# A change to a kernel

A Trainium2 kernel in raw Bass. Each change is traced through the code before it is run; then its result is given, and at the end why.

## The inputs

From the reference program:

~~~python
kernel_name = 'mk_gnn_resnorm_d4_gnn_r32_ba1c04'
~~~

The reference program's inputs, by name, type and shape:

~~~text
x: float32 [3125, 16]
src: int32 [103125]
dst: int32 [103125]
edge_attr_16: float32 [103125, 16]
edge_attr_4: float32 [103125, 4]
edge_type_8: int32 [103125]
edge_type_90: int32 [103125]
edge_weight1: float32 [103125, 1]
node_vec1: float32 [3125, 1]
L0_gnn_eps1: float32 []
L0_gnn_w1a: float32 [16, 16]
L0_gnn_b1a: float32 [16]
L0_gnn_w1b: float32 [16, 16]
L0_gnn_b1b: float32 [16]
L0_gnn_eps2: float32 []
L0_gnn_w2a: float32 [16, 16]
L0_gnn_b2a: float32 [16]
L0_gnn_w2b: float32 [16, 16]
L0_gnn_b2b: float32 [16]
L1_gnn_emb_w: float32 [16, 128]
L1_gnn_emb_b: float32 [128]
L1_gnn_edge_w1: float32 [4, 260, 128]
L1_gnn_edge_b1: float32 [4, 128]
L1_gnn_edge_w2: float32 [4, 128, 128]
L1_gnn_edge_b2: float32 [4, 128]
L1_gnn_node_w1: float32 [4, 256, 128]
L1_gnn_node_b1: float32 [4, 128]
L1_gnn_node_w2: float32 [4, 128, 128]
L1_gnn_node_b2: float32 [4, 128]
L1_gnn_out_w: float32 [128, 16]
L1_gnn_out_b: float32 [16]
L2_gnn_Ws: float32 [16, 16]
L2_gnn_Wa: float32 [1, 48]
L2_gnn_weight: float32 [30, 16, 16]
L2_gnn_w_comp: float32 [90, 30]
L3_gnn_W1: float32 [8, 16, 32]
L3_gnn_root1: float32 [16, 32]
L3_gnn_b1: float32 [32]
L3_gnn_W2: float32 [8, 32, 16]
L3_gnn_root2: float32 [32, 16]
L3_gnn_b2: float32 [16]
~~~

## The kernel

This version passes the check below. Parts that the changes do not touch are left out, as marked.

~~~python
from contextlib import ExitStack
import concourse.bass as bass
from concourse import mybir
from concourse.bass import IndirectOffsetOnAxis
F32 = mybir.dt.float32
I32 = mybir.dt.int32
BF16 = mybir.dt.bfloat16
ALU = mybir.AluOpType
ACT = mybir.ActivationFunctionType
AX = mybir.AxisListType
P = 128
N, FIN = 3125, 16
E = 103125
NB = -(-N // P)
NP = NB * P
G = 4
GE = G * P
U = 4
NT = -(-(E + NB * (P - 1)) // (P * 24)) * 24
NT2 = -(-(E + NB * (P - 1)) // (P * G * U)) * G * U
NG = NT2 // G
K = NG // U
M3 = 3
U3 = 8
MG = M3 - 1
# ... lines 26 to 31 stand in the diff
T = -(-E // (P * 8)) * 8
FULL = E // T
TAIL = E - FULL * T
W = 8
HID, L = 128, 4
NREL, NBAS, NTYPE = 90, 30, 8
J = 4
Q = T // J
KS = 32
# ... lines 41 to 50 left out
def gnn_kernel(nc, a, out):
    with ExitStack() as ctx:
        def sb(name, shape, dt=F32, st=None):
            return (st or ctx).enter_context(nc.sbuf_tensor(name, shape, dt))
        def dram(name, shape, dt=F32):
            return nc.dram_tensor(name, shape, dt, kind="Internal").ap()
        def sem(name):
            return ctx.enter_context(nc.semaphore(name))
# ... lines 59 to 65 left out
        class Signal:
            def __init__(self, name):
                self.sem, self.n = sem(name), 0
            def base(self, adds):
                at = self.n
                self.n += adds
                return at
        v_chain, a_chain, p_chain = Chain("v_chain"), Chain("a_chain"), Chain("p_chain")
        sp_dma, pool_dma, act_dma = Chain("sp_dma"), Chain("pool_dma"), Chain("act_dma")
        to_pe, from_pe = Signal("vector_to_pe"), Signal("pe_to_vector")
        to_act, from_act = Signal("vector_to_act"), Signal("act_to_vector")
# ... lines 77 to 81 left out
        rows_36 = dram("rows_by_turn_3", [NT, 36 * P], BF16)
        place_p = dram("place_by_turn", [NT, P], BF16)
        near_p = dram("near_by_turn", [NT, 2 * P], BF16)
# ... lines 85 to 90 left out
        p_tab = dram("p_tab", [NP, 3 * HID], BF16)
        q_tab = dram("q_tab", [NP, HID])
# ... lines 93 to 104 left out
        nothing = sb("nothing", [P, 512], BF16)
        a_rows = sb("a_rows", [P, 2, FIN])
        a_cols = sb("a_cols", [FIN, 3])
        ps = ctx.enter_context(nc.psum_tensor("ps", [P, 8 * 512], F32))
        banks = [ps[:, 512 * i:512 * (i + 1)] for i in range(8)]
        def by_edge(dst, src, lo=0, hi=T):
            pairs, full16 = [], FULL // 16 * 16
            for p0, p1 in ((0, full16), (full16, FULL)):
                v = src[p0 * T:p1 * T]
                v = v.rearrange("(p t) -> p t", t=T) if len(src.shape) == 1 else v.rearrange("(p t) k -> p t k", t=T)
                pairs.append((dst[p0:p1], v[:, lo:hi]))
            n = min(hi, TAIL) - lo
# ... lines 117 to 122 left out
        with ExitStack() as st:
# ... lines 124 to 127 left out
            b_pe, b_fpe = to_pe.base(1), from_pe.base(1)
            s_init, s_wsa = sem("s_init"), sem("s_wsa")
            with nc.Block() as block:
                @block.gpsimd
                def _(pool):
                    p_chain(pool, pool.memset(ident[:, :], 0.0))
                    p_chain(pool, pool.affine_select(out=ident[:, :], in_=ident[:, :], compare_op=ALU.not_equal,
                                                     fill=1.0, base=0, pattern=[[-1, P]], channel_multiplier=1))
                    kw = dict(allow_small_or_imprecise_dtypes=True)
                    p_chain(pool, pool.iota(iota_row[:, :], [[1, P]], base=0, channel_multiplier=0, **kw))
                    p_chain(pool, pool.iota(iota_p[:, :], [[0, 1]], base=0, channel_multiplier=1, **kw))
                    p_chain(pool, pool.iota(iota8[:, :], [[1, NTYPE]], base=0, channel_multiplier=0, **kw))
# ... lines 140 to 174 left out
        before = sb("before", [P, P])
# ... lines 176 to 179 left out
        with ExitStack() as st:
# ... lines 181 to 186 left out
            with ExitStack() as sa:
# ... lines 188 to 205 left out
                TQ = T // 4
                with nc.Block() as block:
                    @block.gpsimd
                    def _(pool):
# ... lines 210 to 212 left out
                        p_chain(pool, pool.iota(s_row[:, :], [[0, J], [1, KS]], base=0, channel_multiplier=0, **kw))
                        p_chain(pool, pool.iota(j_row[:, :], [[1, J], [0, KS]], base=0, channel_multiplier=0, **kw))
                        p_chain(pool, pool.memset(tri[:, :], 1.0))
                        p_chain(pool, pool.affine_select(out=tri[:, :], in_=tri[:, :], compare_op=ALU.is_gt, fill=0.0,
                                                         base=0, pattern=[[1, P]], channel_multiplier=-1))
                        pool.iota(iota_dump[:, :], [[1, T]], base=P * NT, channel_multiplier=0, **kw).then_inc(s_rows, 1)
                        for k, q in ((0, 2), (1, 0)):
                            lo, hi = q * TQ, (q + 1) * TQ
                            pool.wait_ge(s_times, k + 1)
                            for m in (8, 4, 2):
                                p_chain(pool, pool.tensor_tensor(ea16[:, lo:hi, 0:m], ea16[:, lo:hi, 0:m], ea16[:, lo:hi, m:2 * m], ALU.add))
                            p_chain(pool, pool.tensor_tensor(rec[:, lo:hi, 7], ea16[:, lo:hi, 0], ea16[:, lo:hi, 1], ALU.add))
# ... lines 225 to 236 left out
                    def _(act):
# ... lines 238 to 247 left out
                        act.activation(rec[:, :, 1], dstt[:, :], ACT.Copy).then_inc(s_pack, 1)
                        act.wait_ge(s_ew, 2 * 3 * 16)
                        act.activation(rec[:, :, 2], ew[:, :], ACT.Copy).then_inc(s_pack, 1)
                        act.activation(rec[:, :, 3:7], ea4[:, :, :], ACT.Copy).then_inc(s_pack, 1)
                        for q in (2, 0, 3, 1):
                            lo, hi = q * TQ, (q + 1) * TQ
                            act.wait_ge(s_ea[q], 16 * len(by_edge(ea16, a["edge_attr_16"], lo, hi)))
                            for f in range(FIN):
                                m = act.activation(ea16[:, lo:hi, f], ea16[:, lo:hi, f], ACT.Copy, scale=a_rows[:, 0, f:f + 1])
# ... lines 257 to 259 left out
                    def _(dve):
# ... lines 261 to 285 left out
                        for j in range(J):
                            dve.tensor_tensor(ohs[:, :, j, :], iota_b[:, None, :].to_broadcast([P, Q, KS]),
                                              sbf[:, j * Q:(j + 1) * Q][:, :, None].to_broadcast([P, Q, KS]), ALU.is_equal)
# ... lines 289 to 294 left out
                        for k, q in ((2, 3), (3, 1)):
                            lo, hi = q * TQ, (q + 1) * TQ
                            dve.wait_ge(s_times, k + 1)
                            v_chain(dve, dve.tensor_reduce(rec[:, lo:hi, 7], ea16[:, lo:hi, :], AX.X, ALU.add))
# ... lines 299 to 342 left out
            with nc.Block() as block:
# ... lines 344 to 435 left out
                def _(act):
                    for b in range(len(CB)):
                        act.wait_ge(s_cnt, b + 1)
                        for j in (2, 3):
                            d, v = count_of(b, j)
                            act.activation(d, v, ACT.Copy).then_inc(s_eva, 1)
                    def step(b, h):
# ... lines 443 to 450 left out
                        act.activation(ohtb[:, h, :], got, ACT.Copy).then_inc(r_cp, 1)
                    act.wait_ge(g_mm, 1)
                    act.activation(gg[:, :, :], banks[4][0:NREL, 0:256].rearrange("r (i o) -> r i o", i=16), ACT.Copy).then_inc(g_cp, 1)
# ... lines 454 to 460 left out
                def _(dve):
# ... lines 462 to 479 left out
                    dve.tensor_tensor(cnt[:, :], upto_in[:, :, Q - 1], upto_ex[:, :, 0], ALU.subtract).then_inc(s_sum, 1)
# ... lines 481 to 509 left out
                    def place(b, h, i):
# ... lines 511 to 526 left out
                        dve.tensor_tensor(rpos[:, h, :].rearrange("p (q j) -> p q j", j=J), posf[:, :].rearrange("p (q j) -> p q j", j=J),
                                          dump[:, :].rearrange("p (j q) -> p q j", j=J)[:, bass.ds(2 * b, 2), :], ALU.add).then_inc(ring_ready, 1)
# ... lines 529 to 581 left out
        with ExitStack() as st:
# ... lines 583 to 628 left out
            with nc.Block() as block:
                @block.gpsimd
                def _(pool):
                    kw = dict(allow_small_or_imprecise_dtypes=True)
                    pool.iota(iota_k[:, :], [[1, NB * NB]], base=0, channel_multiplier=0, **kw).then_inc(b_const, 1)
                    pool.iota(iota_t[:, :], [[1, NT]], base=0, channel_multiplier=0, **kw).then_inc(b_const, 1)
                    pool.iota(iv[:, :], [[1, IC]], base=0, channel_multiplier=IC, **kw).then_inc(b_const, 1)
                    pool.iota(tcol[:, :], [[C8, 8]], base=0, channel_multiplier=1, **kw).then_inc(b_const, 1)
                    pool.iota(at_row[:, :], [[0, 1]], base=0, channel_multiplier=G, **kw).then_inc(b_const, 1)
# ... lines 638 to 640 left out
                def _(sp):
# ... lines 642 to 645 left out
                    sp.dma_start(cum_row[:, :], bucket_rows[0:1, :].to_broadcast([P, NB * NB])).then_inc(b_rows, 16)
                    sp.dma_start(v_row[:, :], bucket_rows[1:2, :].to_broadcast([P, NB * NB])).then_inc(b_rows, 16)
                    sp.wait_ge(b_meet, 1)
                    sp_dma(sp, sp.dma_start(meet_rows.rearrange("r (p c) -> p r c", p=P), meet[:, :, :]), 16)
                    sp.dma_start(t_row[:, :], meet_rows[0:1, 0:NIN].to_broadcast([P, NIN])).then_inc(b_tm, 16)
                    sp.dma_start(d_row[:, :], meet_rows[1:2, 0:NIN].to_broadcast([P, NIN])).then_inc(b_tm, 16)
# ... lines 652 to 707 left out
                def _(dve):
# ... lines 709 to 748 left out
                    dve.scalar_tensor_tensor(meet[:, 1, :], mf[:, 1, :], float(P), mf[:, 2, :], ALU.mult, ALU.subtract).then_inc(b_meet, 1)
# ... lines 750 to 778 left out
                    dve.tensor_tensor(dhi[:, :], lt[:, :, 1], dlo[:, :], ALU.subtract).then_inc(b_dec, 1)
# ... lines 780 to 790 left out
                    for g in range(3):
                        dve.wait_ge(b_dt, 2 * g + 2)
                        dve.tensor_tensor(dst_i[:, g * ID:(g + 1) * ID], banks[5][:, 0:ID], d_row[:, g * ID:(g + 1) * ID], ALU.subtract).then_inc(b_dtc, 1)
# ... lines 794 to 806 left out
            low, high, single, tot, rank, mine_a, rank_b, mine_b, u_, pos, pos_a, pos_b, tmp_a, tmp_b, other, pair = (cf[0:C8, i, :] for i in range(16))
# ... lines 808 to 811 left out
            with nc.Block() as block:
                @block.gpsimd
                def _(pool):
                    kw = dict(allow_small_or_imprecise_dtypes=True)
                    pool.iota(iota_n[:, :], [[1, NT]], base=0, channel_multiplier=0, **kw).then_inc(c_const, 1)
                    pool.memset(one1[:, :], 1.0).then_inc(c_const, 1)
                    pool.wait_ge(c_pos, 1)
                    for c in range(8):
                        at = IndirectOffsetOnAxis(ap=ci[0:C8, 2, c:c + 1], axis=0)
                        pool.indirect_dma_start(place_p, at, turned[0:C8, 0, c, :], None).then_inc(c_out, 16)
                    pool.wait_ge(c_near, 2)
                    for c in range(8):
                        at = IndirectOffsetOnAxis(ap=ci[0:C8, 2, c:c + 1], axis=0)
                        pool.indirect_dma_start(near_p, at, near2[0:C8, c, :, :].rearrange("t k p -> t (k p)"), None).then_inc(c_out, 16)
# ... lines 826 to 831 left out
                def _(sp):
                    sp.wait_ge(c_out, 16 * 24)
                    for q in range(3):
                        sp.dma_start(rows_36[:, 12 * P * q:12 * P * (q + 1)], rows_p[:, :]).then_inc(c_three, 16)
                @block.scalar
                def _(act):
                    rows = rowbuf[0:C8, :, :, :].rearrange("t k c p -> t c k p")
                    act.activation(ea12[0:C8, :, 0, :, :], rows, ACT.Copy).then_inc(c_ea, 1)
                    act.wait_ge(c_free, 1)
                    act.activation(ea12[0:C8, :, 1, :, :], rows, ACT.Copy).then_inc(c_ea, 1)
                    act.wait_ge(c_free, 2)
                    act.activation(ea12[0:C8, :, 2, :, :], rows, ACT.Copy).then_inc(c_ea, 1)
# ... lines 844 to 875 left out
                def _(dve):
# ... lines 877 to 943 left out
                    for q in range(2):
                        dve.wait_ge(c_ea, q + 1)
                        dve.tensor_tensor(rows, rows, ea12[0:C8, :, q, :, :], ALU.subtract).then_inc(c_free, 1)
# ... lines 947 to 996 left out
        def edge_pass(mode, table, wide, width):
            masked = mode in ("third", "fourth")
            fourth, third = mode == "fourth", mode == "third"
            M = 4 if masked else 8
# ... lines 1001 to 1015 left out
            with ExitStack() as st:
                from_at = sb(f"from_at{turn}", [1, NIN], I32, st)
                to_at = sb(f"to_at{turn}", [1, NIN], I32, st)
                places = sb(f"places_i{turn}", [P, U, M * P], BF16, st)
# ... lines 1020 to 1024 left out
                with nc.Block() as block:
                    @block.sync
                    def _(sp):
                        sp.dma_start(from_at[:, :], meet_at[(1 if fourth else 0):(2 if fourth else 1), 0:NIN]).then_inc(i_at, 16)
                        sp.dma_start(to_at[:, :], meet_at[(3 if masked else 2):(4 if masked else 3), 0:NIN]).then_inc(i_at, 16)
                        def fetch(k, h):
# ... lines 1031 to 1033 left out
                            sp.dma_start(places[:, h, :], place_i[0:1, bass.ds(n * M * P, M * P)].to_broadcast([P, M * P])).then_inc(i_pl[h], 16)
# ... lines 1035 to 1090 left out
                    def _(act):
                        act.wait_ge(i_at, 32 * (turn + 1))
                        def take(k, h):
# ... lines 1094 to 1097 left out
                            act.activation(rhs[:, h, :, 0:48], got_at(h).rearrange("p (j f) -> p j f", j=M), ACT.Copy).then_inc(i_rhs, 1)
# ... lines 1099 to 1119 left out
                    def _(dve):
                        def build(k, h):
# ... lines 1122 to 1128 left out
                            if mode != "second":
                                o8 = oh8[:, h, :, :] if masked else rhs[:, h, :, 48:56]
                                dve.tensor_tensor(o8, iota8[:, None, :].to_broadcast([P, M, NTYPE]),
                                                  typ_i[:, bass.ds(n * M, M)][:, :, None].to_broadcast([P, M, NTYPE]), ALU.is_equal)
                            dve.tensor_tensor(ohi[:, h, :, :], iota_row[:, None, :].to_broadcast([P, M, P]),
                                              dst_i[:, bass.ds(n * M, M)][:, :, None].to_broadcast([P, M, P]), ALU.is_equal).then_inc(i_oh, 1)
                        def mask(k, h):
# ... lines 1136 to 1139 left out
                            o8 = oh8[:, h, :, :, None].to_broadcast([P, M, NTYPE, f])
                            got = (got_at(h).rearrange("p (j f) -> p j f", j=M)[:, :, None, :].to_broadcast([P, M, NTYPE, f]) if third else
# ... lines 1142 to 1152 left out
        def split(dve, parts, src, tmp_):
            hi, mid, lo = parts
            v_chain(dve, dve.tensor_copy(hi, src))
            v_chain(dve, dve.tensor_tensor(tmp_, src, hi, ALU.subtract))
            v_chain(dve, dve.tensor_copy(mid, tmp_))
            v_chain(dve, dve.tensor_tensor(tmp_, tmp_, mid, ALU.subtract))
# ... lines 1159 to 1166 left out
        def message_pass(xT, wr, yb):
            b_mm, b_cp = from_pe.base(NB * 3), to_pe.base(NB * 3)
# ... lines 1169 to 1172 left out
            with ExitStack() as st:
# ... lines 1174 to 1180 left out
                with nc.Block() as block:
# ... lines 1182 to 1208 left out
                    def _(pe):
# ... lines 1210 to 1219 left out
                        def sums(k, h):
# ... lines 1221 to 1225 left out
                            for j in range(G):
                                m = pe.matmul(ps[:, bass.ds(to[j], 32)], ohi[:, h, j, :], rhs[:, bass.ds(at[j], 1), :].rearrange("p t f -> p (t f)"),
# ... lines 1228 to 1231 left out
                    def _(act):
                        def indices(k, h):
# ... lines 1234 to 1239 left out
                            else:
                                last = (k * U + h) * G + G - 1
                                of = address(mybir.EngineType.Activation, blk_at[0:1, last:last + 1], NB - 1)
                                act.wait_ge(y_ready, (of[0] & 31) + 1)
                            act.activation(idx[:, h, :], rel_s[:, bass.ds((k * U + h) * G, G)], ACT.Copy).then_inc(d_idx, 1)
                        def step(k, h):
# ... lines 1246 to 1248 left out
                            for j in range(G):
                                m = act.activation(gate[:, h, j:j + 1], got[:, h, j, 16:17], ACT.Identity, bias=hea_s[:, bass.ds(n * G + j, 1)])
                            m.then_inc(d_part, 1)
                            act.activation(rhs[:, bass.ds(n * G, G), 16:32], got[:, h, :, 0:16], ACT.Copy)
                            act.wait_ge(d_part, n + 1)
                            for j in range(G):
                                m = act.activation(rhs[:, bass.ds(n * G + j, 1), 0:16].rearrange("p t f -> p (t f)"), got[:, h, j, 0:16], ACT.Copy,
# ... lines 1256 to 1269 left out
                    def _(dve):
# ... lines 1271 to 1277 left out
                        def build(k, h):
# ... lines 1279 to 1281 left out
                            dve.tensor_tensor(ohi[:, h, :, :], iota_row[:, None, :].to_broadcast([P, G, P]),
                                              dst_i[:, bass.ds(n * G, G)][:, :, None].to_broadcast([P, G, P]), ALU.is_equal).then_inc(d_ohi, 1)
                        turns(dve, build, KI)
        def turn_block(src, f, dst, extra=None):
            b_tr, b_cp = from_pe.base(len(CH)), to_pe.base(len(CH))
# ... lines 1287 to 1300 left out
        def features(ws_, ins_, dst, m_, func, bias, add_to=None, mask=None):
            b_mm, b_ev = from_pe.base(len(CH)), from_act.base(len(CH))
# ... lines 1303 to 1332 left out
        def row(t, f=FIN):
            return t[:, None, :].to_broadcast([P, NB, f])
        def each(t, f=FIN):
            return t[:, :, None].to_broadcast([P, NB, f])
        def layernorm(dve, b_act):
# ... lines 1338 to 1340 left out
            v_chain(dve, dve.tensor_tensor(x[:, :, :], x[:, :, :], each(mean), ALU.subtract))
# ... lines 1342 to 1361 left out
        with ExitStack() as st:
# ... lines 1363 to 1367 left out
            for layer, (wa_, ba_, wb_, bb_) in enumerate(((w1a, b1a, w1b, b1b), (w2a, b2a, w2b, b2b))):
                h_in = x if layer == 0 else h
                with nc.Block() as block:
                    @block.vector
                    def _(dve):
                        if layer == 0:
# ... lines 1374 to 1376 left out
                        split(dve, [x3[:, :, q, :] for q in range(3)], h_in[:, :, :], tmp[:, :, :])
                edge_pass("first" if layer == 0 else "second", x3[:, :, :, :].rearrange("p b q f -> p (b q f)"), 48, 56 if layer == 0 else 48)
                with nc.Block() as block:
                    @block.vector
                    def _(dve):
                        for k, b, n in HB:
                            if layer == 0:
                                v_chain(dve, dve.tensor_scalar(nrm_d[:, b:b + n, :], summed(k, n)[:, :, 48:56], 1.0, None, ALU.max))
                            v_chain(dve, dve.scalar_tensor_tensor(agg[:, b:b + n, :], h_in[:, b:b + n, :], eps[:, layer:layer + 1],
# ... lines 1386 to 1388 left out
                        if layer == 0:
# ... lines 1390 to 1394 left out
                if layer == 0:
# ... lines 1396 to 1401 left out
                b_to, b_fr = to_act.base(3), from_act.base(3)
                with nc.Block() as block:
                    @block.vector
                    def _(dve):
# ... lines 1406 to 1408 left out
                        dve.tensor_tensor(h[:, :, :], h[:, :, :], each(mx), ALU.subtract).then_inc(to_act.sem, 1)
# ... lines 1410 to 1412 left out
                        v_chain(dve, dve.tensor_tensor(h[:, :, :], h[:, :, :], each(stat[:, 2, :]), ALU.subtract))
# ... lines 1414 to 1417 left out
                        act.wait_ge(to_act.sem, b_to + 1)
                        act.activation(tmp[:, :, :], h[:, :, :], ACT.Exp).then_inc(from_act.sem, 1)
                        act.wait_ge(to_act.sem, b_to + 2)
                        act.activation(stat[:, 2, :], stat[:, 1, :], ACT.Ln).then_inc(from_act.sem, 1)
                        root_step(act, b_to + 2)
        m_idx, m_oht, m_ohm, m_z1, m_h1, m_z2, m_add, m_h2, m_sum = (
            sem("m_" + n) for n in ("idx", "oht", "ohm", "z1", "h1", "z2", "add", "h2", "sum"))
        m_got = [sem(f"m_got{h}") for h in range(U3)]
# ... lines 1426 to 1439 stand in the diff
            with ExitStack() as st:
                qidx = sb(f"qidx{layer}", [P, U3, M3], I32, st)
# ... lines 1442 to 1449 stand in the diff
                h1 = sb(f"h1{layer}", [P, 2, GW], F32, st)
                h2 = sb(f"h2{layer}", [P, 2, M3, HID], F32, st)
                z1, z2 = ps[:, Z1:Z1 + GW], ps[:, Z2:Z2 + GW]
                part = ps[:, NP - P:NP - P + FEW]
                with nc.Block() as block:
                    @block.gpsimd
                    def _(pool):
                        def gather(k, h):
# ... lines 1458 to 1462 left out
                            for j in range(MG):
                                pool.indirect_dma_start(qg[:, h, j, :], None, q_tab,
# ... lines 1465 to 1467 left out
                    def _(sp):
                        def blocks_of(k, h):
                            n, q = k * U3 + h, h // 2
                            at = address(mybir.EngineType.SP, at_p[0:1, bass.ds(n, 2), :].rearrange("a g j -> a (g j)"), (NB - 1) * P)
                            for i in range(2):
                                sp.dma_start(qb[:, h + i, :], q_tab[bass.ds(at[4 * i + 3], P), :]).then_inc(m_sp[q], 16)
                            for j in range(M3):
                                sp.dma_start(pb[:, h, j, :], p_tab[bass.ds(at[j], P), :]).then_inc(m_sp[q], 16)
                            if q % 2:
                                at = address(mybir.EngineType.SP, to_p[0:1, bass.ds(k * (U3 // 2) + q + 1, 1), 6:7].rearrange("a g j -> a (g j)"), (NB - 1) * P)
                                sp.dma_start(qb[:, second_near(h), :], q_tab[bass.ds(at[0], P), :]).then_inc(m_sp[q], 16)
                        def fetch(k, h):
                            if h % 4:
                                return
                            n, f = k * U3 + h, h // 4
                            if here(k, h, U3):
                                sp.wait_ge(m_z1, g0 + n - U3 + 2)
# ... lines 1485 to 1497 stand in the diff
                    @block.tensor
                    def _(pe):
                        for i in range(7):
                            pe.matmul(banks[i], nothing[:, 0:P], nothing[:, :], start=True, stop=True)
                        to = []
                        def first(k, h):
                            n, q = k * U3 + h, h // 2
                            if here(k, h, 1):
                                pe.wait_ge(m_h1, g0 + n)
                            pe.wait_ge(m_sp[q], 16 * (3 + blocks(q)) * (k0 + k + 1))
                            if h % 4 == 0:
                                pe.wait_ge(m_eat[h // 4], 16 * (k0 + k + 1))
# ... lines 1510 to 1512 left out
                            pe.matmul(z1, we36, eat[:, h, :], start=True, stop=False)
                            for j in range(M3):
                                for q_ in range(3):
                                    pe.matmul(z1[:, j * P:(j + 1) * P], pb[:, h, j, q_ * HID:(q_ + 1) * HID], oht[:, h, j * P:(j + 1) * P], start=False, stop=False)
                            pe.matmul(z1[:, 2 * P:3 * P], qb[:, h, :], ohn[:, h, :], start=False, stop=False)
                            if h % 4 == 3:
                                pe.matmul(z1[:, 2 * P:3 * P], qb[:, second_near(h), :], ohn[:, second_near(h), :], start=False, stop=False)
# ... lines 1520 to 1525 left out
                        def second(k, h):
                            n = k * U3 + h
                            if layer or here(k, h, 1):
                                pe.wait_ge(m_add, g0 + n)
                            pe.wait_ge(m_h1, g0 + n + 1)
                            for j in range(M3):
                                pe.matmul(z2[:, j * P:(j + 1) * P], h1[:, h % 2, j * P:(j + 1) * P], w2, start=True, stop=True)
                            fresh().then_inc(m_z2, 1)
                        def sums(k, h):
# ... lines 1535 to 1537 left out
                            for j in range(M3):
                                m = pe.matmul(ps[:, bass.ds(to[M3 * (1 - h % 2) + j], P)], h2[:, h % 2, j, :], ohm[:, h % 2, j, :],
                                              start=False, stop=True, skip_group_check=True)
                            m.then_inc(m_sum, 1)
                        def take(k, h):
                            to[:] = address(mybir.EngineType.PE, to_p[0:1, bass.ds(k * (U3 // 2) + (h + 1) // 2, 1), :].rearrange("a g j -> a (g j)"), (NB - 1) * P)
# ... lines 1544 to 1561 left out
                    def _(act):
                        at = []
                        def find(k, h):
# ... lines 1565 to 1569 left out
                            at[:] = address(mybir.EngineType.Activation, at_p[0:1, bass.ds(n + 1, 1), :].rearrange("a g j -> a (g j)"), (NB - 1) * P)
                        def fetch(k, h, j):
                            if not here(k, h):
                                return
                            act.dma_start(pb[:, h + 1, j, :], p_tab[bass.ds(at[j], P), :]).then_inc(m_act[h // 2], 16)
                        def one(k, h):
# ... lines 1576 to 1580 left out
                        def two(k, h):
# ... lines 1582 to 1584 left out
                        def step(k, h):
                            if here(k, h, 2):
                                two(*moved(k, h, -2))
# ... lines 1588 to 1591 left out
                            one(k, h)
# ... lines 1593 to 1596 left out
                        for h in (0, 2, 4):
                            find(0, h)
                            for j in range(M3):
                                fetch(0, h, j)
                        turns(act, step, K3, U3)
                        two(K3 - 1, U3 - 2)
                        two(K3 - 1, U3 - 1)
                    @block.vector
                    def _(dve):
                        def indices(k, h):
# ... lines 1607 to 1610 left out
                            dve.tensor_copy(qidx[:, h, :], col_p[:, bass.ds((k * U3 + h) * M3, M3)]).then_inc(m_idx, 1)
                        def add(k, h):
# ... lines 1613 to 1617 left out
                            dve.tensor_tensor(h2[:, h % 2, :, :], z2.rearrange("p (j f) -> p j f", j=M3),
                                              b2[:, None, :].to_broadcast([P, M3, HID]), ALU.add)
                            if layer or here(k, h, 1):
                                dve.wait_ge(m_add, g0 + n)
                            dve.tensor_tensor(rim, rim, part, ALU.add).then_inc(m_add, 1)
                        def build(k, h):
# ... lines 1624 to 1628 left out
                            dve.wait_ge(m_pl[h // 4], 48 * (k0 + k + 1))
                            dve.tensor_scalar(ohn[:, h, :], nears[:, h, :], iota_p[:, 0:1], None, ALU.is_equal)
                            if h % 4 == 3:
                                dve.tensor_scalar(ohn[:, second_near(h), :], nears[:, second_near(h), :], iota_p[:, 0:1], None, ALU.is_equal)
                            dve.tensor_scalar(oht[:, h, :], places[:, h, :], iota_p[:, 0:1], None, ALU.is_equal).then_inc(m_oht, 1)
                        def build_m(k, h):
# ... lines 1635 to 1637 left out
                            for j in range(M3):
                                t = n * M3 + j
                                m = dve.tensor_scalar(ohm[:, h % 2, j, :], iota_row[:, :], loc_p[:, bass.ds(t, 1)],
                                                      w_p[:, bass.ds(t, 1)], ALU.is_equal, ALU.mult)
# ... lines 1642 to 1653 left out
                        turns(dve, step, K3, U3)
                        add(K3 - 1, U3 - 2)
                        build_m(K3 - 1, U3 - 2)
                        add(K3 - 1, U3 - 1)
                        build_m(K3 - 1, U3 - 1)
                        dve.wait_ge(m_sum, g0 + G3)
                        v_chain(dve, dve.tensor_tensor(rim, rim, part, ALU.add))
        with ExitStack() as st:
            hT = sb("hidT", [P, NP], F32, st)
# ... lines 1663 to 1683 stand in the diff
                    v_chain(dve, dve.memset(maskT[:, N:NP], 0.0))
                    v_chain(dve, dve.memset(aggT[:, N:NP], 0.0))
                    v_chain(dve, dve.memset(eat[:, :, :], 0.0))
                    v_chain(dve, dve.memset(we36[:, :], 0.0))
                    for q, (lo, hi) in enumerate(((0, 12), (12, 24), (24, 36))):
                        v_chain(dve, dve.tensor_scalar(part36[:, 0:1], iota_p[0:36, :], float(lo), None, ALU.is_ge))
                        v_chain(dve, dve.tensor_scalar(part36[:, 1:2], iota_p[0:36, :], float(hi), None, ALU.is_lt))
                        v_chain(dve, dve.tensor_tensor(third[:, q:q + 1], part36[:, 0:1], part36[:, 1:2], ALU.mult))
                    dve.wait_ge(w1_in, 16 * len(w_of_l1))
                @block.sync
                def _(sp):
# ... lines 1695 to 1711 stand in the diff
                    return banks[1 + c % 2]
                def pq_bank(b):
                    return banks[3 + b % 4]
                with nc.Block() as block:
                    @block.tensor
                    def _(pe):
                        def summed_up(c):
                            if not first:
                                if c % 2:
                                    pe.wait_ge(u_sum_a.sem, s_a + c // 2 + 1)
                                else:
                                    pe.wait_ge(u_sum_v.sem, s_v + c // 2 + 1)
                        def one(c):
                            at, n = CH[c]
                            summed_up(c)
                            if c >= 2:
                                pe.wait_ge(u_mid.sem, s_mid + c - 1)
                            if first:
                                pe.matmul(one_bank(c)[:, 0:n], wemb[:, :], xT[:, at:at + n], start=True, stop=True).then_inc(u_one.sem, 1)
                                return
                            pe.matmul(one_bank(c)[:, 0:n], wn1[:, layer, 0, :], hT[:, at:at + n], start=True, stop=False)
                            pe.matmul(one_bank(c)[:, 0:n], wn1[:, layer, 1, :], aggT[:, at:at + n], start=False, stop=True).then_inc(u_one.sem, 1)
                        def two(c):
                            at, n = CH[c]
                            summed_up(min(c + 1, 2))
                            pe.wait_ge(u_mid.sem, s_mid + c + 1)
                            if c >= 2:
                                pe.wait_ge(u_new.sem, s_new + c - 1)
                            pe.matmul(two_bank(c)[:, 0:n], wn2[:, layer, :], nT[:, at:at + n], start=True, stop=True).then_inc(u_two.sem, 1)
                        def tables(c):
                            if first:
                                pe.wait_ge(u_mid.sem, s_mid + c + 1)
                            else:
                                pe.wait_ge(u_new.sem, s_new + c + 1)
                            for b in chunk_blocks(c):
                                if b < 4:
# ... lines 1748 to 1753 stand in the diff
                            if c < nc_:
                                one(c)
                            if not first and 1 <= c <= nc_:
                                two(c - 1)
                            if not last and c >= 2:
                                tables(c - 2)
                    @block.scalar
                    def _(act):
                        if not first:
                            for i in (1, 3, 5):
                                act.activation(aggT[:, 512 * i:512 * i + 512], banks[i], ACT.Copy).then_inc(u_sum_a.sem, 1)
                        def mid(c):
                            at, n = CH[c]
                            act.wait_ge(u_one.sem, s_one + c + 1)
                            if first:
                                act.activation(hT[:, at:at + n], one_bank(c)[:, 0:n], ACT.Identity, bias=bemb[:, 0:1]).then_inc(u_mid.sem, 1)
                            else:
# ... lines 1771 to 1780 stand in the diff
                            if not last and c >= 2:
                                for b in chunk_blocks(c - 2):
                                    leave(b)
                    @block.vector
                    def _(dve):
                        if not first:
                            for i in (0, 2, 4, 6):
                                n = min(512, N - 512 * i)
                                dve.tensor_copy(aggT[:, 512 * i:512 * i + n], rim[:, :] if i == 6 else banks[i][:, 0:n]).then_inc(u_sum_v.sem, 1)
                        if first:
                            dve.wait_ge(mask_in, 32)
                        def new(c):
                            at, n = CH[c]
                            dve.wait_ge(u_two.sem, s_two + c + 1)
                            v_chain(dve, dve.scalar_tensor_tensor(grown[:, c % 2, 0:n], two_bank(c)[:, 0:n], bn2[:, layer:layer + 1],
# ... lines 1796 to 1811 stand in the diff
                            return third[:, q:q + 1].to_broadcast([36, L * HID])
                        if first:
                            p_chain(pool, pool.tensor_copy(we_part[:, :], we[:, :]))
                            p_chain(pool, pool.tensor_tensor(we36[0:36, :], we_part[:, :], mine_of(0), ALU.mult))
                            for q in (1, 2):
                                p_chain(pool, pool.tensor_tensor(we[:, :], we[:, :], we_part[:, :], ALU.subtract))
                                p_chain(pool, pool.tensor_copy(we_part[:, :], we[:, :]))
                                p_chain(pool, pool.tensor_tensor(we_mine[:, :], we_part[:, :], mine_of(q), ALU.mult))
# ... lines 1820 to 1842 stand in the diff
                update(layer)
            nodes([(hT, wout[:, :])], FIN, 0)
            b_to, b_fr = to_act.base(1), from_act.base(1)
            with nc.Block() as block:
                @block.vector
                def _(dve):
                    o = banks[0][:, 0:NB * FIN].rearrange("p (b f) -> p b f", b=NB)
                    v_chain(dve, dve.tensor_tensor(tmp[:, :, :], o, row(bout), ALU.add))
                    v_chain(dve, dve.tensor_tensor(tmp[:, :, :], tmp[:, :, :], each(nodev), ALU.mult))
# ... lines 1852 to 1857 left out
        with ExitStack() as st:
            s3 = sb("s3", [P, NB], F32, st)
            with ExitStack() as sy:
                wr = sb("wr", [FIN, NREL, 17], F32, sy)
                yb = sb("yb", [P, 2, NREL * 17], F32, sy)
                xT = sb("xT2", [FIN, NP], F32, sy)
# ... lines 1864 to 1869 left out
                with nc.Block() as block:
                    @block.vector
                    def _(dve):
                        dve.wait_ge(wl_in, 16)
                        v_chain(dve, dve.tensor_copy(wr[:, :, 16:17], a_cols[:, None, 0:1].to_broadcast([FIN, NREL, 1])))
                        v_chain(dve, dve.tensor_tensor(tmp[:, :, :], x[:, :, :], a_rows[:, 1:2, :].to_broadcast([P, NB, FIN]), ALU.mult))
                        v_chain(dve, dve.tensor_reduce(s3[:, :], tmp[:, :, :], AX.X, ALU.add))
                message_pass(xT, wr, yb)
            b_to, b_fr = to_act.base(1), from_act.base(1)
            with nc.Block() as block:
                @block.vector
                def _(dve):
                    got = ps[:, 0:NB * 32].rearrange("p (b f) -> p b f", f=32)
                    for lo, hi in ((0, 16), (16, NB)):
                        v_chain(dve, dve.tensor_tensor(tmp[:, lo:hi, :], got[:, lo:hi, 16:32], each(s3)[:, lo:hi, :], ALU.mult))
                        v_chain(dve, dve.tensor_tensor(tmp[:, lo:hi, :], tmp[:, lo:hi, :], got[:, lo:hi, 0:16], ALU.add))
# ... lines 1886 to 1890 left out
        with ExitStack() as st:
# ... lines 1892 to 1900 left out
            with nc.Block() as block:
                @block.vector
                def _(dve):
                    dve.wait_ge(w3_in, 16 * len(w_of_l3))
                    split(dve, [x3[:, :, q, :] for q in range(3)], x[:, :, :], tmp[:, :, :])
            def weighted(b, n):
                return ps[:, P * b:P * (b + n)].rearrange("p (b r f) -> p b r f", b=n, r=NTYPE), \
                    nrm_d[:, b:b + n, :, None].to_broadcast([P, n, NTYPE, 16])
# ... lines 1909 to 1919 left out
            b_mm, b_cp = from_pe.base(len(CH)), to_pe.base(len(CH))
            with nc.Block() as block:
# ... lines 1922 to 1931 left out
                def _(dve):
                    for c, (at, n) in enumerate(CH):
# ... lines 1934 to 1936 left out
                        dve.tensor_tensor(r, banks[c % 2][:, 0:n], z[0], ALU.subtract).then_inc(to_pe.sem, 1)
                        dve.wait_ge(to_pe.sem, b_cp + c + 1)
                        v_chain(dve, dve.tensor_copy(z[1], r))
                        v_chain(dve, dve.tensor_tensor(r, r, z[1], ALU.subtract))
# ... lines 1941 to 1951 left out
            b_to, b_fr = to_act.base(1), from_act.base(1)
# ... lines 1953 to 1983 left out
~~~

## The check

Each version is built for the chip and then run in the instruction-level simulator with its race detector on. The run must end, and the outputs must be finite and agree with the reference within bounds. A version can fail by a data race, a semaphore race, a deadlock, NaN or inf, wrong values, a read of memory that it has not written, or a refusal by the build. The simulator fills memory that was never written with NaN and refuses most reads of bytes that still belong to an earlier tile. The race detector takes semaphore waits and drains, with what follows from them, as order. Queue order serves between TensorE's matmuls and transposes, except in the row-tile case below; on another engine it does not order a compute instruction's write after an earlier compute instruction's read, whatever the distance. It also counts as data races, when nothing orders them, two engines on one PSUM bank and 32-partition quadrant, reads included; two matmuls from different row tiles of one tiling mode into one bank and quadrant; and two Pool instructions in which different Q7 cores both read or both write the same 16 partitions, the cores being counted from each operand's start partition. A wait on an engine's compute instruction covers its earlier compute instructions. Most reads of SBUF or PSUM bytes last written under another tensor's name are refused, padding included.

## Change 1, to the kernel above

~~~diff
--- before.py
+++ after.py
@@ -26,6 +26,7 @@
 G3 = NT // M3
 K3 = G3 // U3
 GW = M3 * P
+RB = 4
 NA, NB2 = G3 // 4 * 3, G3 // 4
 assert NA <= NT - NB * (NB - 1) and NA + NB2 <= NT - NB * (NB - 1) // 2
 assert NG <= 256
@@ -1426,14 +1427,22 @@
         m_sp, m_act = ([sem(f"m_{n}{q}") for q in range(U3 // 2)] for n in ("sp", "act"))
         m_pl, m_eat = ([sem(f"m_{n}{q}") for q in range(U3 // 4)] for n in ("pl", "eat"))
         Z1, Z2, FEW = 3584, NP, N - (NB - 1) * P
+        def second_near(h):
+            return U3 + h // 4
+        def lists_of_four(sp, n, h, f, places, nears, eat):
+            sp.dma_start(places[:, h:h + 4, :].rearrange("p g e -> p (g e)"),
+                         place_p[bass.ds(n * M3, 4 * M3), :].rearrange("(a t) p -> a (t p)", a=1).to_broadcast([P, 4 * GW])).then_inc(m_pl[f], 16)
+            sp.dma_start(nears[:, h:h + 4, :],
+                         near_p[bass.ds(n * M3, 4 * M3), 0:P].rearrange("(a g j) p -> a g j p", a=1, j=M3)[:, :, 2, :].to_broadcast([P, 4, P])).then_inc(m_pl[f], 16)
+            sp.dma_start(nears[:, second_near(h), :], near_p[bass.ds(n * M3 + 4 * M3 - 1, 1), P:2 * P].to_broadcast([P, P])).then_inc(m_pl[f], 16)
+            sp.dma_start(eat[0:36, h:h + 4, :].rearrange("r g (t p) -> r (g t) p", p=P),
+                         rows_36[bass.ds(n * M3, 4 * M3), :].rearrange("t (r p) -> r t p", p=P)).then_inc(m_eat[f], 16)
         def edge_mlp(layer, we36, w2, b1, b2, rim):
             g0, k0 = layer * G3, layer * K3
             def here(k, h, lag=0):
                 return not isinstance(k, int) or lag <= k * U3 + h < G3
             def blocks(q):
                 return 2 + q % 2
-            def second_near(h):
-                return U3 + h // 4
             def moved(k, h, by):
                 d, slot = divmod(h + by, U3)
                 return (k + d if d else k), slot
@@ -1442,8 +1451,6 @@
                 qg = sb(f"qg{layer}", [P, U3, MG, HID], F32, st)
                 pb = sb(f"pb{layer}", [P, U3, M3, 3 * HID], BF16, st)
                 qb = sb(f"qb{layer}", [P, U3 + 2, HID], F32, st)
-                places = sb(f"places{layer}", [P, U3, GW], BF16, st)
-                nears = sb(f"nears{layer}", [P, U3 + 2, P], BF16, st)
                 oht = sb(f"oht{layer}", [P, U3, GW], BF16, st)
                 ohn = sb(f"ohn{layer}", [P, U3 + 2, P], F32, st)
                 ohm = sb(f"ohm{layer}", [P, 2, M3, P], F32, st)
@@ -1485,13 +1492,7 @@
                             blocks_of(k, h)
                             if here(k, h, U3):
                                 sp.wait_ge(m_z1, g0 + n - U3 + 4)
-                            sp.dma_start(places[:, h:h + 4, :].rearrange("p g e -> p (g e)"),
-                                         place_p[bass.ds(n * M3, 4 * M3), :].rearrange("(a t) p -> a (t p)", a=1).to_broadcast([P, 4 * GW])).then_inc(m_pl[f], 16)
-                            sp.dma_start(nears[:, h:h + 4, :],
-                                         near_p[bass.ds(n * M3, 4 * M3), 0:P].rearrange("(a g j) p -> a g j p", a=1, j=M3)[:, :, 2, :].to_broadcast([P, 4, P])).then_inc(m_pl[f], 16)
-                            sp.dma_start(nears[:, second_near(h), :], near_p[bass.ds(n * M3 + 4 * M3 - 1, 1), P:2 * P].to_broadcast([P, P])).then_inc(m_pl[f], 16)
-                            sp.dma_start(eat[0:36, h:h + 4, :].rearrange("r g (t p) -> r (g t) p", p=P),
-                                         rows_36[bass.ds(n * M3, 4 * M3), :].rearrange("t (r p) -> r t p", p=P)).then_inc(m_eat[f], 16)
+                                lists_of_four(sp, n, h, f, places, nears, eat)
                             blocks_of(k, h + 2)
                         sp.wait_ge(c_three, 48)
                         turns(sp, fetch, K3, U3)
@@ -1663,21 +1664,19 @@
             aggT = sb("aggT", [P, NP], F32, st)
             nT = sb("nT", [P, NP], F32, st)
             maskT = sb("maskT", [P, NP], F32, st)
-            q_out = sb("q_out", [P, 4, HID], F32, st)
-            p_out = sb("p_out", [P, 4, 3, HID], BF16, st)
-            left = sb("left", [P, 4, HID], F32, st)
-            grown = sb("grown", [P, 2, 512], F32, st)
             we_part = sb("we_part", [36, L * HID], BF16, st)
             we_mine = sb("we_mine", [36, L * HID], BF16, st)
             we36 = sb("we36", [P, L * HID], BF16, st)
             eat = sb("eat", [P, U3, GW], BF16, st)
+            places = sb("places", [P, U3, GW], BF16, st)
+            nears = sb("nears", [P, U3 + 2, P], BF16, st)
             third = sb("third", [36, 3], BF16, st)
             part36 = sb("part36", [36, 2], F32, st)
             b2 = sb("b2", [P, L, HID], F32, st)
             rim = sb("rim", [P, N - (NB - 1) * P], F32, st)
             xT = sb("xT1", [FIN, NP], F32, st)
-            pq_out = [sem(f"pq_out{i}") for i in range(4)]
-            pq_n = [0] * 4
+            pq_out = [sem(f"pq_out{i}") for i in range(RB)]
+            pq_n = [0] * RB
             with nc.Block() as block:
                 @block.vector
                 def _(dve):
@@ -1695,17 +1694,26 @@
                     sp.dma_start(maskT[:, 0:N], a["node_vec1"].rearrange("n a -> a n").to_broadcast([P, N])).then_inc(mask_in, 16)
                     sp.dma_start(b2[:, :, :].rearrange("p l f -> p (l f)"), spread(a["L1_gnn_edge_b2"].rearrange("l f -> (l f)"), L * HID)).then_inc(mask_in, 16)
             turn_block(x, FIN, xT)
-            u_sum_v, u_sum_a, u_one, u_mid, u_two, u_new, u_pq, u_hi, u_rest, u_split = (
-                Signal("u_" + n) for n in ("sum_v", "sum_a", "one", "mid", "two", "new", "pq", "hi", "rest", "split"))
+            u_sum_v, u_sum_a, u_one, u_mid, u_two, u_new, u_pq, u_hi, u_rest, u_split, u_low = (
+                Signal("u_" + n) for n in ("sum_v", "sum_a", "one", "mid", "two", "new", "pq", "hi", "rest", "split", "low"))
             def chunk_blocks(c):
                 return range(4 * c, min(4 * c + 4, NB))
             def update(layer):
+                nx = layer + 1
+                with ExitStack() as sy:
+                    grown = sb(f"grown{nx}", [P, 2, 512], F32, sy)
+                    q_out = sb(f"q_out{nx}", [P, RB, HID], F32, sy)
+                    p_out = sb(f"p_out{nx}", [P, RB, 3, HID], BF16, sy)
+                    left = sb(f"left{nx}", [P, RB, HID], F32, sy)
+                    update_block(layer, grown, q_out, p_out, left)
+            def update_block(layer, grown, q_out, p_out, left):
                 first, last, nx = layer < 0, layer == L - 1, layer + 1
                 nc_ = len(CH)
                 s_v, s_a = u_sum_v.base(0 if first else 4), u_sum_a.base(0 if first else 3)
                 s_one, s_mid = (u.base(nc_) for u in (u_one, u_mid))
                 s_two, s_new = (u.base(0 if first else nc_) for u in (u_two, u_new))
-                s_pq, s_hi, s_rest, s_split = (u.base(0 if last else NB) for u in (u_pq, u_hi, u_rest, u_split))
+                s_pq, s_rest, s_split, s_low = (u.base(0 if last else NB) for u in (u_pq, u_rest, u_split, u_low))
+                s_hi = u_hi.base(0 if last else 2 * NB)
                 def one_bank(c):
                     return banks[7 if c % 2 == 0 else 0]
                 def two_bank(c):
@@ -1748,6 +1756,7 @@
                                     summed_up(3 + b)
                                 else:
                                     pe.wait_ge(u_rest.sem, s_rest + b - 3)
+                                    pe.wait_ge(u_hi.sem, s_hi + 2 * (b - 3))
                                 pe.matmul(pq_bank(b)[:, 0:2 * HID], hT[:, b * P:(b + 1) * P],
                                           wpq[:, nx, :, :].rearrange("p k f -> p (k f)"), start=True, stop=True).then_inc(u_pq.sem, 1)
                         for c in range(nc_ + 2):
@@ -1771,10 +1780,10 @@
                                 act.activation(nT[:, at:at + n], one_bank(c)[:, 0:n], ACT.Silu, bias=bn1[:, layer:layer + 1]).then_inc(u_mid.sem, 1)
                         def leave(b):
                             act.wait_ge(u_pq.sem, s_pq + b + 1)
-                            if pq_n[b % 4] + 32 * (b // 4) > 0:
-                                act.wait_ge(pq_out[b % 4], pq_n[b % 4] + 32 * (b // 4))
-                            act.activation(p_out[:, b % 4, 0, :], pq_bank(b)[:, 0:HID], ACT.Copy)
-                            act.activation(q_out[:, b % 4, :], pq_bank(b)[:, HID:2 * HID], ACT.Copy).then_inc(u_hi.sem, 1)
+                            if pq_n[b % RB] + 32 * (b // RB) > 0:
+                                act.wait_ge(pq_out[b % RB], pq_n[b % RB] + 32 * (b // RB))
+                            act.activation(p_out[:, b % RB, 0, :], pq_bank(b)[:, 0:HID], ACT.Copy).then_inc(u_hi.sem, 1)
+                            act.activation(q_out[:, b % RB, :], pq_bank(b)[:, HID:2 * HID], ACT.Copy).then_inc(u_hi.sem, 1)
                         for c in range(nc_ + 2):
                             if c < nc_:
                                 mid(c)
@@ -1796,16 +1805,22 @@
                                                                   hT[:, at:at + n], ALU.add, ALU.add))
                             dve.tensor_tensor(hT[:, at:at + n], grown[:, c % 2, 0:n], maskT[:, at:at + n], ALU.mult).then_inc(u_new.sem, 1)
                         def rest(b):
-                            dve.wait_ge(u_hi.sem, s_hi + b + 1)
-                            if b >= 4:
-                                dve.wait_ge(u_split.sem, s_split + b - 3)
-                            dve.tensor_tensor(left[:, b % 4, :], pq_bank(b)[:, 0:HID], p_out[:, b % 4, 0, :], ALU.subtract).then_inc(u_rest.sem, 1)
+                            dve.wait_ge(u_hi.sem, s_hi + 2 * b + 1)
+                            dve.tensor_tensor(left[:, b % RB, :], pq_bank(b)[:, 0:HID], p_out[:, b % RB, 0, :], ALU.subtract).then_inc(u_rest.sem, 1)
+                        def low(b):
+                            dve.wait_ge(u_split.sem, s_split + b + 1)
+                            dve.tensor_tensor(p_out[:, b % RB, 2, :], left[:, b % RB, :], p_out[:, b % RB, 1, :], ALU.subtract).then_inc(u_low.sem, 1)
                         for c in range(nc_ + 2):
                             if not first and 1 <= c <= nc_:
                                 new(c - 1)
                             if not last and c >= 2:
                                 for b in chunk_blocks(c - 2):
                                     rest(b)
+                                    if b >= 2:
+                                        low(b - 2)
+                        if not last:
+                            low(NB - 2)
+                            low(NB - 1)
                     @block.gpsimd
                     def _(pool):
                         def mine_of(q):
@@ -1820,23 +1835,23 @@
                                 p_chain(pool, pool.tensor_tensor(we36[0:36, :], we36[0:36, :], we_mine[:, :], ALU.add))
                         if not last:
                             for b in range(NB):
-                                r, p3 = left[:, b % 4, :], p_out[:, b % 4, :, :]
                                 pool.wait_ge(u_rest.sem, s_rest + b + 1)
-                                p_chain(pool, pool.tensor_copy(p3[:, 1, :], r))
-                                p_chain(pool, pool.tensor_tensor(r, r, p3[:, 1, :], ALU.subtract))
-                                pool.tensor_copy(p3[:, 2, :], r).then_inc(u_split.sem, 1)
+                                pool.tensor_copy(p_out[:, b % RB, 1, :], left[:, b % RB, :]).then_inc(u_split.sem, 1)
                     @block.sync
                     def _(sp):
                         if not last:
+                            for h in range(0, U3, 4):
+                                lists_of_four(sp, h, h, h // 4, places, nears, eat)
                             for b in range(NB):
-                                sp.wait_ge(u_split.sem, s_split + b + 1)
-                                sp.dma_start(p_tab[b * P:(b + 1) * P, :], p_out[:, b % 4, :, :].rearrange("p q f -> p (q f)")).then_inc(pq_out[b % 4], 16)
-                                sp.dma_start(q_tab[b * P:(b + 1) * P, :], q_out[:, b % 4, :]).then_inc(pq_out[b % 4], 16)
-                            for h in range(4):
-                                sp.wait_ge(pq_out[h], pq_n[h] + 32 * len(range(h, NB, 4)))
+                                sp.wait_ge(u_low.sem, s_low + b + 1)
+                                sp.wait_ge(u_hi.sem, s_hi + 2 * (b + 1))
+                                sp.dma_start(p_tab[b * P:(b + 1) * P, :], p_out[:, b % RB, :, :].rearrange("p q f -> p (q f)")).then_inc(pq_out[b % RB], 16)
+                                sp.dma_start(q_tab[b * P:(b + 1) * P, :], q_out[:, b % RB, :]).then_inc(pq_out[b % RB], 16)
+                            for h in range(RB):
+                                sp.wait_ge(pq_out[h], pq_n[h] + 32 * len(range(h, NB, RB)))
                 if not last:
-                    for h in range(4):
-                        pq_n[h] += 32 * len(range(h, NB, 4))
+                    for h in range(RB):
+                        pq_n[h] += 32 * len(range(h, NB, RB))
             update(-1)
             for layer in range(L):
                 edge_mlp(layer, we36[:, layer * HID:(layer + 1) * HID], w2[:, layer, :], b1[:, layer:layer + 1], b2[:, layer, :], rim[:, :])
~~~

### Trace

1. The diff, hunk by hunk.
 - a: `RB = 4`, a ring depth for names that used a literal 4.
 - b: `second_near` moves outward and a helper `lists_of_four` holds four SP DMAs into `places`, `nears` and `eat`, counted on `m_pl[f]` and `m_eat[f]`.
 - c: the per-layer `places` and `nears` leave `edge_mlp`; its fetch calls the helper only under `here(k, h, U3)`.
 - d: `places` and `nears` are allocated beside `eat`; `grown`, `q_out`, `p_out`, `left` move into a scope per `update`.
 - e: new signal `u_low`; `u_hi` gets `2 * NB` counts per update.
 - f: PE adds a wait on `u_hi` before reusing a `pq_bank`.
 - g: ACT increments `u_hi` after the hi copy and again after the q copy.
 - h: DVE `rest` waits for `2 * b + 1` and loses its `u_split` wait; a DVE `low` writes the third part.
 - i: Pool keeps one copy per block.
 - j: SP prefetches the lists for h = 0 and 4, then waits on `u_low` and `u_hi` before the table stores.

2. Counts of the prefetch. NT = 840, so G3 = 280 and K3 = 35. Layer 0, k = 0: `here(0, h, 8)` is false for h = 0 and h = 4, so nothing is issued in `edge_mlp`; `update(-1)` has issued n = 0 and n = 4, giving `m_pl[0]` and `m_pl[1]` 48 each. `dve.wait_ge(m_pl[h // 4], 48 * (k0 + k + 1))` asks for 48 at k = 0. The 34 later trips bring it to 48 * 35. In layer 1, k0 = 35 and `update(0)` brings it to 48 * 36, as asked. `m_eat` follows in 16s. The last update has `last` true and prefetches nothing. The counts agree.

3. Overwriting by the prefetch. `update(0)` writes `places`, `nears` and `eat` after the edge block of layer 0; DVE waits there for `m_sum` at `g0 + G3`, behind every matmul and build. The rows of `eat` beyond 36 come from the earlier memset under the same name, and only rows 0 to 35 are rewritten. No stale name is read.

4. Sources of the prefetch. `place_p` and `near_p` are written under `c_out`, and SP itself passed `sp.wait_ge(c_out, 16 * 24)`. `rows_36` is written by three SP DMAs that increment `c_three`. Is that waited for before `update(-1)` reads `rows_36`? The printed wait `sp.wait_ge(c_three, 48)` stands in `edge_mlp`, which runs after `update(-1)`. The new SP code begins with the lists and no such wait. The Trainium skill's DMA page states that two DMAs through one engine are not ordered and that the completion semaphore is the ordering. On the printed lines, the read of rows 0 to 11 of `rows_36` at n = 0 is unordered with their writing. Lines 844 to 996 and some of `edge_pass` are left out and could hold another wait, so this stays a strong suspicion.

5. Space. During the edge layers, q_out 2 KiB, p_out 3 KiB, left 2 KiB and grown 4 KiB are now released, while `places` 6 KiB and `nears` 2.5 KiB only change scope. During an update about 8.5 KiB is added where the edge buffers are absent. Growth gives no reason for a refusal.

6. The `left` ring without the `u_split` wait. For b = 4, `rest(4)` overwrites `left[:, 0]`, read by Pool's copy of block 0 and by DVE's `low(0)`. DVE queue order does not count for write after read. `rest(4)` waits for `u_hi` 9, the hi copy of block 4; that copy follows ACT's wait on `pq_out[0]`, whose DMAs follow SP's wait on `u_low` 1, which is `low(0)`, itself behind `u_split` 1. Both reads are ordered. The same chain orders Pool's write of part 1 and DVE's write of part 2 against the earlier store.

7. Liveness. NB = 25. `low(b - 2)` runs after `rest(b)`, and `low(23)`, `low(24)` close the sequence. `rest(6)` needs `leave(6)`, which needs the stores of block 2, which need `low(2)`, issued after `rest(4)`. No cycle appears. The two stores of block b wait for 2b + 2 of `u_hi` and b + 1 of `u_low`; at b = 24 these are 50 and 25, the full totals.

8. PE reuse of a bank. Before block b = 4, PE waits for `u_rest` 1 and `u_hi` 2, so both readers of bank 3 for block 0 have finished. That closes PE against the readers. The readers against each other remain.

9. The two readers of one bank. ACT runs
 `act.activation(p_out[:, b % RB, 0, :], pq_bank(b)[:, 0:HID], ACT.Copy).then_inc(u_hi.sem, 1)` and then
 `act.activation(q_out[:, b % RB, :], pq_bank(b)[:, HID:2 * HID], ACT.Copy).then_inc(u_hi.sem, 1)`.
 DVE runs `dve.wait_ge(u_hi.sem, s_hi + 2 * b + 1)` and then subtracts from `pq_bank(b)[:, 0:HID]`. For b = 0 the bank is `banks[3]`: `u_hi` reaches 1 at the end of the hi copy, DVE is released, and the q copy reads columns 128 to 255 of the same bank in all four quadrants.
 Does any line hold one back? DVE would need 2, and it waits for 1. ACT waits on `u_rest` nowhere in `leave`. Previously the sole increment came after the q copy, so DVE was behind both.
 The Trainium skill's PSUM page says a ScalarE read with a VectorE read on one bank and quadrant raises the collision, disjoint columns included. At b = 12 the pair is on bank 3 again with waits 25 against 26, and at b = 24 with 49 against 50. Every block has the gap.

10. Other operands. Pool's one copy per block touches only SBUF tiles (`left`, `p_out`); `low` reads two SBUF tiles starting at partition 0. Nothing there is illegal for its engine.

11. Weighing. Counts, rings and liveness close. Step 9 is an unordered ACT and DVE pair on one PSUM bank, met in `update(-1)` at block 0 on every schedule. Step 4 adds a probable unordered DRAM pair in the same block, of the same class. The forecast is a data race.

Verdict before the run: it fails with a data race (chance of passing: 3 in 100).

### Result

The version failed with a data race.

~~~text
PsumBankConflict: PSUM bank conflict (core 0): DVE READ(ps) and the earlier Activation READ(ps) both use PSUM bank 3, partitions 0-31, and nothing orders them: the earlier instruction is Activation instruction #2577 and engine DVE is only synchronized with Activation instructions through #2576.
Prior Instruction I-8406 : ACT Activation out=[dt.float32@q_out0_set:[[512, 128], [1, 128]]] in=[dt.float32@ps_set+1664:[[4096, 128], [1, 128]], 0, 1, 0] func=ActivationFunctionType.Copy  update:S[u_hi]++1
Current Instruction I-8512 : DVE TensorTensor wait:S[u_hi]>=1 out=[dt.float32@left0_set:[[512, 128], [1, 128]]] in=[dt.float32@ps_set+1536:[[4096, 128], [1, 128]], dt.bfloat16@p_out0_set:[[1536, 128], [1, 128]]] op=AluOpType.subtract  update:S[u_rest]++1
~~~

## Trying a fix

Step 9 found it: for block 0 on bank 3, DVE's `u_hi` wait of 1 covers Activation through #2576, while #2577, the copy into `q_out0`, remains unordered. DVE needs 2 * b + 2. Step 4's likely missing `c_three` wait is mended before the lists too.

~~~diff
--- before.py
+++ after.py
@@ -1806,5 +1806,5 @@
                             dve.tensor_tensor(hT[:, at:at + n], grown[:, c % 2, 0:n], maskT[:, at:at + n], ALU.mult).then_inc(u_new.sem, 1)
                         def rest(b):
-                            dve.wait_ge(u_hi.sem, s_hi + 2 * b + 1)
+                            dve.wait_ge(u_hi.sem, s_hi + 2 * b + 2)
                             dve.tensor_tensor(left[:, b % RB, :], pq_bank(b)[:, 0:HID], p_out[:, b % RB, 0, :], ALU.subtract).then_inc(u_rest.sem, 1)
                         def low(b):
@@ -1841,4 +1841,5 @@
                     def _(sp):
                         if not last:
+                            sp.wait_ge(c_three, 48)
                             for h in range(0, U3, 4):
                                 lists_of_four(sp, h, h, h // 4, places, nears, eat)
~~~

DVE now starts on a bank after both ACT copies, and neither copy waits for that DVE read, so no cycle arises; at b = 24 the wait is 50, the full total. The three stores into `rows_36` give `c_three` 48 before the update, so SP cannot stall on it. No space is added. The remaining risk is a fault in left-out lines or in the prefetch that the first race hid. Chance of passing: 87 in 100.

The patched version passed the check.

The run confirms that the patched version passes the check; it was not run on a chip. The `2 * b + 2` wait cures the bank fault and gives up the overlap of DVE's subtraction with the q copy. The hi copy's own count now releases nobody early, and PE's `u_hi` wait is implied by `u_rest`. The `c_three` wait was a guess at left-out lines and was not tested alone, so its need is unproven.

## Why change 1 failed

The deciding rule, in the Trainium skill's PSUM page and in the check, is that two engines may not access one bank and quadrant with nothing ordering them, reads and disjoint columns included. Before the change the hi copy had no increment, and the only `u_hi` count of a block came after the q copy, so DVE stood behind both. A chip could meet this fault: the page measured overlapping ScalarE and VectorE reads of one bank and quadrant raising the collision error, with colliding readers mostly getting wrong data.

The trace in hindsight. The forecast was right, and step 9 decided it. Step 11's "probable unordered DRAM pair" is not settled by the patched version: it adds `sp.wait_ge(c_three, 48)` in the same try, so its pass does not tell whether the left-out lines already held that order. The counts recompute: NT 840, G3 280, K3 35, 48 on `m_pl[f]` per call of `lists_of_four`, `u_hi` waits 25 and 49 at blocks 12 and 24 in the failing version. Steps 2, 3, 6 and 7 are supported by the patched version, which keeps the prefetch and the ring.

To carry over. When one semaphore count is split so that a second engine may start sooner, check that the instructions after the earlier count do not access a PSUM bank and quadrant that the released engine also accesses, reads and disjoint columns included, unless something else orders the two.
